# A change to a kernel

A Trainium2 kernel in raw Bass. Each change is traced through the code before it is run; then its result is given, and at the end why.

## The inputs

From the reference program:

~~~python
kernel_name = 'mk_prb_d2_jaxref_r8_bd7df1'
~~~

The reference program's inputs, by name, type and shape:

~~~text
L0_attn_x: float32 [8, 256, 128]
L0_attn_Wq: float32 [128, 128]
L0_attn_bq: float32 [128]
L0_attn_Wk: float32 [128, 128]
L0_attn_bk: float32 [128]
L0_attn_Wv: float32 [128, 128]
L0_attn_bv: float32 [128]
L0_attn_Wo: float32 [128, 128]
L0_attn_bo: float32 [128]
L0_ffn_Wr: float32 [128, 8]
L0_ffn_W1: float32 [8, 128, 512]
L0_ffn_b1: float32 [8, 512]
L0_ffn_W2: float32 [8, 512, 128]
L0_ffn_b2: float32 [8, 128]
L1_attn_Wq: float32 [128, 128]
L1_attn_bq: float32 [128]
L1_attn_Wk: float32 [128, 32]
L1_attn_bk: float32 [32]
L1_attn_Wv: float32 [128, 32]
L1_attn_bv: float32 [32]
L1_attn_Wo: float32 [128, 128]
L1_attn_bo: float32 [128]
L1_ffn_ln_scale: float32 [128]
L1_ffn_ln_bias: float32 [128]
L1_ffn_router_w: float32 [8, 128]
L1_ffn_router_b: float32 [8]
L1_ffn_up_w: float32 [8, 512, 128]
L1_ffn_up_b: float32 [8, 512]
L1_ffn_down_w: float32 [8, 128, 512]
L1_ffn_down_b: float32 [8, 128]
~~~

## The kernel

This version passes the check below. Parts that the changes do not touch are left out, as marked.

~~~python
from contextlib import ExitStack
import numpy as np
import concourse.bass as bass
from concourse import mybir
F32 = mybir.dt.float32
F32R = mybir.dt.float32r
BF16 = mybir.dt.bfloat16
U32 = mybir.dt.uint32
ALU = mybir.AluOpType
ACT = mybir.ActivationFunctionType
AX = mybir.AxisListType
P = 128
NB, T, C = 8, 256, 128
NT = NB * T // P
TPB = T // P
NH, HD = 16, 8
NKV = 4
E0, H0 = 8, 512
CAP = int(T / E0 * 1.25)
NSLOT = E0 * CAP
GCH = [(0, 3), (3, 3), (6, 2)]
E1, H1 = 8, 512
# ... lines 23 to 26 left out
NROW = NTILE * P
GRP = 4
NGRP = (NTILE + GRP - 1) // GRP
SCALE = float(HD) ** -0.5
# ... lines 31 to 38 stand in the diff
CO_I8 = 4 * P + 2 * T
CO_IN = CO_I8 + E0
CO_SEL = CO_IN + CAP
CO_THR = CO_SEL + 4
# ... lines 43 to 49 stand in the diff
CO_LN = CO_RW + E1
CO_UB = CO_LN + 2
NCONST = CO_UB + 2 * (KS + 16) + KS + 4 + 4 + HC
def constants(w):
# ... lines 54 to 62 left out
    for row in range(P):
        i = row % HD
        a, b = (cos, sin) if i < HD // 2 else (sin, cos)
        t[row, CO_C:CO_C + T] = a[i % (HD // 2)]
        t[row, CO_S:CO_S + T] = b[i % (HD // 2)]
# ... lines 68 to 77 stand in the diff
    for a in range(2):
        t[:, CO_BQ + 2 + a] = halves(w["L1_attn_bq"], a)
        t[0:NKV * HD, CO_BQ + 4 + a] = halves(w["L1_attn_bk"], a)
    t[:, CO_B1:CO_B1 + E0 * HC] = w["L0_ffn_b1"].reshape(E0 * HC, P).T
# ... lines 82 to 90 left out
def layer_weights(w):
    q1, k1 = w["L1_attn_Wq"], w["L1_attn_Wk"]
    return [np.concatenate([w["L0_attn_Wq"], w["L0_attn_Wk"], w["L0_attn_Wv"], w["L0_attn_Wo"], w["L0_ffn_Wr"]], axis=1),
            np.concatenate([halves(q1, 0), halves(q1, 1), halves(k1, 0), halves(k1, 1), w["L1_attn_Wv"], w["L1_attn_Wo"]],
# ... lines 95 to 100 stand in the diff
    for t in range(2 * NB + 3):
        a, b, c, d = (divmod(x, NB) if 0 <= x < 2 * NB else None for x in (t, t - 1, t - 2, t - 3))
        g, e = (x if 0 <= x < NB else None for x in (t - 3, t - 4))
        def add(kind, batch, *rest):
            if batch is not None:
                plan.append((kind, *batch, *rest))
        def ffn0(kind, batch, *rest):
            if batch is not None:
                plan.append((kind, 0, batch, *rest))
        def layer1(kind, batch):
# ... lines 111 to 120 stand in the diff
            if t == 1 and u == 0:
                plan += [("cum",), ("keys",)]
            if t == 3 and u == 0:
                plan.append(("rcon",))
# ... lines 125 to 153 stand in the diff
                plan.append(("r1" + "cd"[u],))
            if t == NB + 4 and u == 4:
                plan.append(("rank",))
            if t == NB + 4 and u == 5:
                plan.append(("slots",))
            if t == NB + 4 and u in (5, 8, 11):
                plan += [("scat", i) for i in range(2 * (u // 3 - 1), 2 * (u // 3 - 1) + 2)]
            if t == NB + 5 and u % 3 == 2:
                plan += [("scat", i) for i in range((6, 9, 11, 14, 16)[u // 3], (6, 9, 11, 14, 16)[u // 3 + 1])]
            if NB + 6 <= t < NB + 9 and u % 3 == 2:
                k = 4 * (t - NB - 6) + u // 3
                plan += [("back", i) for i in range(NT * k // 12, NT * (k + 1) // 12)]
            if t == NB + 8 and u in (6, 8):
                plan.append(("yc", u // 2 - 3))
            if t == NB + 9 and u in (0, 2, 4, 6, 7, 9):
                plan.append(("yc", {0: 2, 2: 3, 4: 4, 6: 5, 7: 6, 9: 7}[u]))
            if u == 4:
# ... lines 171 to 200 stand in the diff
            plan.append(("moe",))
    return plan
def nat_unit(v):
    return (0, range(2 * v, 2 * v + 2)) if v < 2 else (1, range(v - 2, v - 1))
UP_BANKS, TURN_BANKS, DOWN_BANKS = ("N0", "N1", "S0"), ("M0", "S1"), ("P0", "M1")
FFN_BANKS = "N0 N1 S0 S1 M0 M1".split()
# ... lines 207 to 256 left out
def build(nc, w, table, wp_d, moe_d, out):
    ctx = ExitStack()
    with ctx:
        def sb(name, shape, dt=F32):
            return ctx.enter_context(nc.sbuf_tensor(name, shape, dt))
        def sem(name):
            return ctx.enter_context(nc.semaphore(name))
        def dram(name, shape):
            return nc.dram_tensor(name, shape, F32, kind="Internal").ap()
        X = sb("X", [P, NT, C])
        XN = sb("XN", [P, NT, C])
        XT = sb("XT", [P, NT * P])
        K = sb("consts", [P, NCONST])
        ident, ones = K[:, CO_ID:CO_ID + P], K[:, CO_ONE:CO_ONE + P]
        cosr, sinr = K[:, CO_C:CO_C + T], K[:, CO_S:CO_S + T]
        identb, maskb, trib, oneb = (sb(n, [P, P], BF16) for n in ("identb", "maskb", "trib", "oneb"))
# ... lines 273 to 282 left out
        b1T, b2T = K[:, CO_B1:CO_B1 + E0 * HC], K[:, CO_B2:CO_B2 + E0]
        upb = K[:, CO_UB:NCONST]
        ucol = [sb(f"ucol{i}", [P, HC]) for i in range(2)]
        d2row = sb("d2row", [E1, C])
        rw, lns, lnb = K[:, CO_RW:CO_RW + E1], K[:, CO_LN:CO_LN + 1], K[:, CO_LN + 1:CO_LN + 2]
# ... lines 288 to 295 left out
        stats2, mv2 = sb("stats2", [P, NT, 6]), sb("mv2", [P, NT, 2])
        rstd2 = sb("rstd2", [P, NT])
        XQ = sb("XQ", [P, 4, T], F32R)
        ROT = [sb(f"ROT{i}", [P, 4, T]) for i in range(2)]
# ... lines 300 to 307 stand in the diff
        rcp = sb("rcp", [P, TPB, NH])
        ON = sb("ON", [P, TPB, C])
        ONT = sb("ONT", [P, T])
# ... lines 311 to 331 left out
        DM = late(6656, TPB * NSLOT).rearrange("p (q e n) -> p q e n", q=TPB, e=E0)
        GM = late(7296, TPB * NSLOT).rearrange("p (q e n) -> p q e n", q=TPB, e=E0)
# ... lines 334 to 346 left out
        E_XT = [late(7168 + P * i, P) for i in range(2)]
        gT = [LATE[0:E1, 7424 + 512 * i:7424 + 512 * (i + 1)] for i in range(2)]
        names = "N0 N1 S0 S1 P0 P1 M0 M1".split()
# ... lines 350 to 356 stand in the diff
        va_ok, zero_ok, ones_ok = sem("va_ok"), sem("zero_ok"), sem("ones_ok")
        mv_ok, rstd_ok, xn_ok, xt_ok = sem("mv_ok"), sem("rstd_ok"), sem("xn_ok"), sem("xt_ok")
        xbo_ok = sem("xbo_ok")
        dstep = sem("dstep")
        pstep = sem("pstep")
        vpea_ok, vpeb_ok = sem("vpea_ok"), sem("vpeb_ok")
        sel_ok, exin_ok, ex_ok, key_ok, gate_ok, lg_ok, xt0_ok = (
            sem(n) for n in ("sel_ok", "exin_ok", "ex_ok", "key_ok", "gate_ok", "lg_ok", "xt0_ok"))
        qhi_ok, qlo_ok, rot_ok, rsub_ok = sem("qhi_ok"), sem("qlo_ok"), sem("rot_ok"), sem("rsub_ok")
        scr_w = sem("scr_w")
# ... lines 367 to 374 stand in the diff
        x1_ok = sem("x1_ok")
        fw_in = [sem(f"fw_in{i}") for i in range(2)]
        up_full, up_free, h_ok, y_full, y_ok = (sem(n) for n in ("up_full", "up_free", "h_ok", "y_full", "y_ok"))
        ys_ok, x2_ok, mvb_ok, rstdb_ok, xnb_ok, ybo_ok = (sem(n) for n in ("ys_ok", "x2_ok", "mvb_ok", "rstdb_ok", "xnb_ok", "ybo_ok"))
        lg1_ok = sem("lg1_ok")
        mvc_ok, rstdc_ok, rc_ok, rcin_ok = sem("mvc_ok"), sem("rstdc_ok"), sem("rc_ok"), sem("rcin_ok")
        g1_ok = sem("g1_ok")
        xs_zero, ew_in = sem("xs_zero"), sem("ew_in")
        selx_ok, slot_ok, home_ok, cum_ok = sem("selx_ok"), sem("slot_ok"), sem("home_ok"), sem("cum_ok")
        scat_w = sem("scat_w")
        xs_in, ys_w = ([sem(f"{n}{i}") for i in range(2)] for n in ("xs_in", "ys_w"))
        back_in = [sem(f"back_in{i}") for i in range(4)]
        et_full, et_ok, ew1_ok, ew2_ok, eu_full, eh_ok, ey_full, ey_ok, eu_in = (
            sem(n) for n in ("et_full", "et_ok", "ew1_ok", "ew2_ok", "eu_full", "eh_ok", "ey_full", "ey_ok", "eu_in"))
        gT_full, gT_ok, b2_full, b2_ok = (sem(n) for n in ("gT_full", "gT_ok", "b2_full", "b2_ok"))
        moe_ok, yc_ok = sem("moe_ok"), sem("yc_ok")
        ucol_ok = sem("ucol_ok")
        xh_ok, xl_ok, wh_ok = sem("xh_ok"), sem("xl_ok"), sem("wh_ok")
        out_sem = sem("out_sem")
        prologue = [("xt", 0)]
        plan = attention_plan()
        def seq(L, b):
            return L * NB + b
        def released(use):
            kind = use[0]
            if kind == "xt":
                return xt0_ok, use[1] + 1
            if kind == "moe":
# ... lines 403 to 409 left out
            L, b, n = use[1], use[2], seq(use[1], use[2])
            if kind == "nat":
                return nm_ok, 12 * n + use[3] + 1
            if kind == "st":
                return exp_ok, 12 * n + 3 * use[3] + use[4] + 1
            if kind == "o":
                return ocp_ok, 2 * n + use[3] + 1
            if kind == "otr":
                return on_ok, 2 * n + use[3] + 1
# ... lines 419 to 425 stand in the diff
                return {"py": ys_ok, "po": x2_ok, "px": xt_ok, "pl": lg1_ok}[kind], b + 1
            return {"ott": (ont_ok, n + 1), "proj": (x1_ok, n + 1), "val": (val_ok, n + 1), "dsm": (xd_ok, b + 1)}[kind]
        def back(L, b, k):
            n = seq(L, b) - k
            return n // NB, n % NB
        before, filled, last_use, count = {}, {}, {}, dict.fromkeys(names, 0)
        def lay(plan):
            for item in plan:
                for n, use in bank_uses(item):
                    if (n, use) in filled:
                        continue
                    before[n, use] = last_use.get(n)
                    last_use[n] = use
                    if use[0] in ("moe", "ffn"):
                        continue
                    if use[0] == "o":
                        filled[n, use] = pv_ok, 4 * seq(use[1], use[2]) + 2 * use[3] + 2
# ... lines 443 to 446 left out
        def await_free(eng, n, use):
            if before[n, use] is not None:
                eng.wait_ge(*released(before[n, use]))
        def await_full(eng, n, use):
            eng.wait_ge(*filled[n, use])
        x_d = w["L0_attn_x"].rearrange("b (q p) c -> p (b q) c", p=P)
        out_d = out.rearrange("b (q p) c -> p (b q) c", p=P)
        def row(name):
            return w[name].rearrange("(a c) -> a c", a=1)
        def down_rows(name, n):
            return row(name).broadcast_to((P, n))
        block = ctx.enter_context(nc.Block())
        @block.sync
        def _(sp):
            sp.dma_start(X[:, 0:4, :], x_d[:, 0:4, :]).then_inc(x0_in, 16)
            sp.dma_start(K[:, 0:P], table[:, 0:P]).then_inc(id_in, 16)
            sp.dma_start(X[:, 4:NT, :], x_d[:, 4:NT, :]).then_inc(x_in, 16)
            def stack(L, b):
                n, s = seq(L, b), seq(L, b) % NSTK
                rows = P if L == 0 else NKV * HD
                xq = XQ[:].bitcast(F32)
                sp.wait_ge(qlo_ok, n + 1)
                sp.dma_start(scr[L][b][0][:, 0:2, :], xq[:, 0:1, :].broadcast_to((P, 2, T))).then_inc(scr_w, 16)
                sp.dma_start(scr[L][b][0][:, 2, :], xq[:, 1, :]).then_inc(scr_w, 16)
# ... lines 471 to 482 stand in the diff
                      .then_inc(stk_in[s], 16)
                    if L == 0:
                        sp.dma_start(stk[rows, KS:, :].rearrange("x (c r) t -> x r c t", r=4)[:, r],
                                     scr[L][b][1].rearrange("(r c d) s t -> r (d s) c t", r=4, d=HD)[r])\
                          .then_inc(stk_in[s], 16)
# ... lines 488 to 503 stand in the diff
                        stack(*item[1:])
                    if item[0] == "mrow":
                        mrow(*item[1:])
            def ffn():
                with sp.Fori(2, E0 - 1, 2) as e0:
                    for i in range(2):
                        sp.wait_ge(y_full, e0 + (i - 1))
                        sp.dma_start(F_W[i][:, 0:H0], w["L0_ffn_W1"][bass.ds(e0 + i, 1)].rearrange("a p n -> (a p) n"))\
                          .then_inc(fw_in[i], 16)
                        sp.dma_start(F_W[i][:, H0:].rearrange("p (m c) -> p m c", m=HC),
                                     w["L0_ffn_W2"][bass.ds(e0 + i, 1)].rearrange("a (m p) c -> p (a m) c", p=P))\
                          .then_inc(fw_in[i], 16)
            def load_group(g):
                n = min(GRP, NTILE - GRP * g)
                if g >= 2:
                    sp.wait_ge(et_full, GRP * (g - 1))
                sp.dma_start(E_X[g % 2][:, 0:n, :],
                             xs[P * GRP * g:P * (GRP * g + n)].rearrange("(j p) c -> p j c", p=P)).then_inc(xs_in[g % 2], 16)
            def store_group(g):
                n = min(GRP, NTILE - GRP * g)
                sp.wait_ge(ey_ok, GRP * g + n)
                sp.dma_start(ysl[P * GRP * g:P * (GRP * g + n)].rearrange("(j p) c -> p j c", p=P),
                             E_Y[g % 2][:, 0:n, :]).then_inc(ys_w[g % 2], 16)
            def moe():
                sp.wait_ge(scat_w, 16 * 2 * NT)
# ... lines 529 to 536 left out
            for e in range(2):
                sp.dma_start(F_W[e][:, 0:H0], w["L0_ffn_W1"][e]).then_inc(fw_in[e], 16)
                sp.dma_start(F_W[e][:, H0:].rearrange("p (m c) -> p m c", m=HC),
                             w["L0_ffn_W2"][e].rearrange("(m p) c -> p m c", p=P)).then_inc(fw_in[e], 16)
            at, to = plan.index(("ffn",)), plan.index(("moe",))
            attention(plan[first:at])
            ffn()
            sp.wait_ge(va_ok, NV)
            sp.dma_start(xs.rearrange("(j p) c -> p j c", p=P), zero[:, None, :].broadcast_to((P, NTILE, C))).then_inc(xs_zero, 16)
# ... lines 546 to 548 left out
            for tc in range(4):
                sp.wait_ge(yc_ok, 2 * tc + 2)
                sp.wait_ge(x1_ok, NB + 2 * tc + 2)
                sp.dma_start(out_d[:, 4 * tc:4 * tc + 4, :], X[:, 4 * tc:4 * tc + 4, :]).then_inc(out_sem, 16)
            sp.wait_ge(out_sem, 64)
        @block.gpsimd
        def _(pool):
            pool.memset(mhalf[:], -0.5).then_inc(pstep, 1)
            def zeros(i):
                pool.memset(STK[i][0:QK_ROWS, KS:, :].bitcast(F32), 0.0).then_inc(zero_ok, 1)
# ... lines 559 to 573 left out
            pool.tensor_tensor(X[:], X[:], bob[0][:, None, :].broadcast_to((P, NT, C)), ALU.add).then_inc(xbo_ok, 1)
# ... lines 575 to 579 left out
            def mask(L, b, g):
                n = 4 * seq(L, b) + g
                pool.wait_ge(exp_ok, 3 * (n + 1))
                diag = [PT[:, g, 0:2, :].rearrange("k r (i q) -> k (r i) q", i=2)[:, :, 0:P],
# ... lines 584 to 588 left out
            def gated(b):
                if b > 0:
                    await_full(pool, "M0", ("gt", 0, b - 1, 1))
                pool.wait_ge(dm_ok, NB + b + 1)
# ... lines 593 to 635 left out
            for item in plan:
# ... lines 637 to 642 left out
                if item[0] == "back":
# ... lines 644 to 652 left out
        @block.scalar
        def _(act):
            act.dma_start(WP[0][:], wp_d[0]).then_inc(w_in, 16)
# ... lines 656 to 665 stand in the diff
                act.activation(XT[:, 512 * i:512 * (i + 1)], bank[n][:], ACT.Copy).then_inc(xt0_ok, 1)
            act.wait_ge(k_in, 16)
            copy_xt0(0)
# ... lines 669 to 674 left out
            def high(L, b):
                n, i = seq(L, b), b % 2
                if n >= 1:
                    act.wait_ge(scr_w, 64 * n)
                if L == 0:
                    await_full(act, "M1", ("qk", L, b))
                    act.activation(XQ[:, 0, :], bank["M1"][:, 0:T], ACT.Identity, bias=bcol[:, 0:1])
                    act.activation(XQ[:, 2, :], bank["M1"][:, T:2 * T], ACT.Identity, bias=bcol[:, 1:2])\
                        .then_inc(qhi_ok, 1)
                else:
                    act.wait_ge(rsub_ok, b + 1)
                    act.activation(XQ[:, 0, :], ROT[i][:, 0, :], ACT.Copy)
                    act.activation(XQ[0:32, 2, :], ROT[i][0:32, 2, :], ACT.Copy).then_inc(qhi_ok, 1)
            def exps(L, b, g, r):
                n, u = 4 * seq(L, b) + g, 3 * g + r
                s = f"S{u % 2}"
                if r == 0 and n >= 4:
# ... lines 692 to 703 stand in the diff
                    await_full(act, "P1", ("otr", *back(L, b, 1), 1))
                p = f"P{h}"
                await_full(act, p, ("o", L, b, h))
                act.activation(OT[:, 512 * h:512 * (h + 1)], bank[p][:], ACT.Copy).then_inc(ocp_ok, 1)
            def copy_ont(L, b):
                n = seq(L, b)
                await_full(act, "P0", ("ott", L, b))
                if n >= 1:
                    await_full(act, "P1", ("proj", *back(L, b, 1)))
                act.activation(ONT[:], bank["P0"][:, 0:T], ACT.Copy).then_inc(ont_ok, 1)
            def copy_xd(b):
                await_full(act, "M0", ("dsm", 0, b))
                act.activation(xd[:, b, :, :].rearrange("c e n -> c (e n)"), bank["M0"][:, 0:NSLOT], ACT.Copy)\
                    .then_inc(xd_ok, 1)
            def copy_gt(b, k):
                if k == 0:
                    await_full(act, "M1", ("gt", 0, b, 0))
                    if b >= 2:
                        await_full(act, f"M{b % 2}", ("po", 1, b - 2))
# ... lines 723 to 725 left out
                else:
                    await_full(act, "M0", ("gt", 0, b, 1))
# ... lines 728 to 730 left out
            def copy_ys(b):
                await_full(act, f"M{b % 2}", ("py", 1, b))
                if b >= 1:
                    await_full(act, f"M{(b - 1) % 2}", ("po", 1, b - 1))
# ... lines 735 to 739 left out
            def copy_xt(b):
                await_full(act, f"M{b % 2}", ("px", 1, b))
                act.activation(XT[:, T * b:T * (b + 1)], bank[f"M{b % 2}"][:, 0:T], ACT.Copy).then_inc(xt_ok, 1)
            def ffn():
                with act.Fori(0, E0 - 1, 2) as e0:
                    for i in range(2):
                        act.activation(ucol[i][:], b1T[:, bass.ds((e0 + i) * HC, HC)], ACT.Copy).then_inc(ucol_ok, 1)
                        act.wait_ge(ucol_ok, e0 + (i + 1))
                        for m in range(HC):
                            act.wait_ge(up_full, HC * (e0 + i) + (m + 1))
                            act.activation(F_H[i][:, NSLOT * m:NSLOT * (m + 1)],
                                           bank[f"{'NS'[m // 2]}{m % 2}"][:, 0:NSLOT], ACT.Relu,
                                           bias=ucol[i][:, m:m + 1]).then_inc(h_ok, 1)
            def expert_weights(e):
                at = expert_home(e)
                act.dma_start(EW[:, at:at + 4, :].rearrange("p a t -> p (a t)"), moe_d[e]).then_inc(ew_in, 16)
            def gate_rows():
                for g in range(4):
# ... lines 758 to 760 left out
                    act.activation(gT[g % 2], bank[f"N{g % 2}"][0:E1, :], ACT.Copy).then_inc(gT_ok, 1)
            def moe():
                gate_rows()
                for j in range(NTILE):
# ... lines 765 to 768 left out
                    for m in range(HC):
                        act.activation(E_H[j % 2][:, P * m:P * (m + 1)], bank[UP_BANKS[j % 3]][:, P * m:P * (m + 1)],
                                       ACT.Gelu, bias=ucol[j % 2][:, m:m + 1]).then_inc(eh_ok, 1)
                act.wait_ge(eh_ok, HC * NTILE)
                act.sem_inc(moe_ok, 1)
            def attention(plan):
                for item in plan:
                    k = item[0]
# ... lines 777 to 788 stand in the diff
                        max_high(*item[1:])
                    if k == "ocp":
                        copy_o(*item[1:])
                    if k == "oev":
# ... lines 793 to 813 left out
        def _(dve):
# ... lines 815 to 860 left out
            def route():
                await_full(dve, "P0", ("lg",))
# ... lines 863 to 873 left out
                dve.tensor_tensor(dlt[:], lg[:], top[:, :, 0:1].broadcast_to((P, NT, E0)), ALU.subtract)\
# ... lines 875 to 878 left out
                dve.tensor_tensor(gate[:], ex[:], rz[:, :, None].broadcast_to((P, NT, E0)), ALU.mult).then_inc(gate_ok, 1)
            def keys():
                await_full(dve, "P1", ("cum",))
                dve.scalar_tensor_tensor(out=key[:].rearrange("p a e -> p (a e)"), in0=bank["P1"][:, 0:NT * E0],
                                         scalar=1.0, in1=sel[:].rearrange("p a e -> p (a e)"),
                                         op0=ALU.add, op1=ALU.mult).then_inc(key_ok, 1)
                dve.wait_ge(key_ok, 1)
# ... lines 886 to 897 stand in the diff
                n, i = seq(L, b), b % 2
                dve.wait_ge(qhi_ok, n + 1)
                if L == 0:
                    for j in range(2):
                        last = dve.scalar_tensor_tensor(out=XQ[:, 2 * j + 1, :], in0=bank["M1"][:, j * T:(j + 1) * T],
                                                        scalar=bcol[:, j:j + 1], in1=XQ[:, 2 * j, :].bitcast(F32),
                                                        op0=ALU.add, op1=ALU.subtract)
                    last.then_inc(qlo_ok, 1)
                else:
                    for j, rows in ((0, P), (2, NKV * HD)):
                        last = dve.tensor_tensor(XQ[0:rows, j + 1, :], ROT[i][0:rows, j, :],
                                                 XQ[0:rows, j, :].bitcast(F32), ALU.subtract)
                    last.then_inc(qlo_ok, 1)
            def rotary(b):
                i = b % 2
                if b >= 2:
                    dve.wait_ge(qlo_ok, NB + b - 1)
                dve.wait_ge(rc_ok, 1)
                for j, (n, rows, col) in enumerate((("M1", P, 2), ("M0", NKV * HD, 4))):
                    await_full(dve, n, ("qk", 1, b))
                    for a, tab in ((0, cosr), (1, sinr)):
                        last = dve.scalar_tensor_tensor(out=ROT[i][0:rows, 2 * j + a, :],
                                                        in0=bank[n][0:rows, a * T:(a + 1) * T],
                                                        scalar=bcol[0:rows, col + a:col + a + 1], in1=tab[0:rows, :],
                                                        op0=ALU.add, op1=ALU.mult)
                last.then_inc(rot_ok, 1)
            def values(L, b):
                n = seq(L, b)
                nk = NH if L == 0 else NKV
                await_full(dve, "M0", ("val", L, b))
# ... lines 928 to 930 left out
                if n >= NV:
                    dve.wait_ge(pv_ok, 4 * (n - NV + 1))
                dve.tensor_tensor(VA[n % NV][:, :, 0:nk, 0:HD],
# ... lines 934 to 943 stand in the diff
                for q in range(TPB):
                    await_full(dve, f"P{q}", ("otr", L, b, q))
                    o = bank[f"P{q}"][:].rearrange("q (h w) -> q h w", w=32)
                    link(dve.reciprocal(rcp[:, q, :, None], o[:, :, HD:HD + 1]))
                    if n >= 1 and q == 0:
                        await_full(dve, "P0", ("ott", *back(L, b, 1)))
                    dve.tensor_tensor(ON[:, q, :].rearrange("q (h d) -> q h d", h=NH), o[:, :, 0:HD],
                                      rcp[:, q, :, None].broadcast_to((P, NH, HD)), ALU.mult).then_inc(on_ok, 1)
            def residual(L, b):
                n = seq(L, b)
                await_full(dve, "P1", ("proj", L, b))
                if L == 0:
                    dve.wait_ge(xbo_ok, 1)
                else:
                    dve.wait_ge(ybo_ok, b + 1)
                    yc = sum(1 for x in plan[:plan.index(("res", 1, b))] if x[0] == "yc")
                    if yc > 0:
                        dve.wait_ge(yc_ok, yc)
                dve.tensor_tensor(X[:, 2 * b:2 * b + 2, :], bank["P1"][:, 0:T].rearrange("q (t c) -> q t c", t=2),
                                  X[:, 2 * b:2 * b + 2, :], ALU.add).then_inc(x1_ok, 1)
            def dispatch(b, again):
                if not again and b > 0:
                    await_full(dve, "M0", ("dsm", 0, b - 1))
                if again:
                    dve.wait_ge(xd_ok, NB)
# ... lines 969 to 974 left out
            def router_constants():
# ... lines 976 to 978 left out
                await_full(dve, "M0", ("rcon",))
                dve.tensor_copy(rc[:, 0, :], bank["M0"][:, 0:E1])
                dve.tensor_tensor(rc[:, 1, :], bank["M0"][:, E1:2 * E1], rbb[:], ALU.add).then_inc(rc_ok, 1)
            def combine(b):
                s = slice(2 * b, 2 * b + 2)
                await_full(dve, f"M{b % 2}", ("po", 1, b))
                dve.wait_ge(x1_ok, b + 1)
# ... lines 986 to 1008 left out
            def logits(b):
# ... lines 1010 to 1012 left out
                await_full(dve, f"M{b % 2}", ("pl", 1, b))
# ... lines 1014 to 1017 left out
                dve.tensor_tensor(ex[:, s, :], bank[f"M{b % 2}"][:, 0:2 * E1].rearrange("p (a e) -> p a e", e=E1), dlt[:, s, :],
                                  ALU.subtract).then_inc(lg1_ok, 1)
# ... lines 1020 to 1037 left out
            def slots():
# ... lines 1039 to 1042 left out
                await_full(dve, "M0", ("rank",))
                dve.tensor_copy(cumt, bank["M0"][:, 0:(NT + 1) * E1].rearrange("p (i e) -> p i e", e=E1)).then_inc(cum_ok, 1)
                dve.wait_ge(cum_ok, 1)
                many = cmp[:, 0:NT, :].rearrange("p j e -> p (j e)").rearrange("p (e j) -> p e j", e=E1)
# ... lines 1047 to 1072 left out
            def moe():
                dve.wait_ge(home_ok, 1)
                dve.wait_ge(ew_in, 16 * E1)
                def weights(j, at):
                    if j >= 2:
                        dve.wait_ge(eu_full, j - 1)
                    dve.tensor_copy(E_W1[j % 2].rearrange("p (a t) -> p a t", a=2), EW[:, bass.ds(at, 2), :]).then_inc(ew1_ok, 1)
                    if j >= 2:
                        dve.wait_ge(eh_ok, HC * (j - 1))
                    dve.tensor_copy(ucol[j % 2][:], upb[:, bass.ds(at, HC)]).then_inc(eu_in, 1)
# ... lines 1083 to 1086 left out
                    dve.tensor_copy(E_W2[j % 2].rearrange("p (a t) -> p a t", a=2), EW[:, bass.ds(at + 2, 2), :]).then_inc(ew2_ok, 1)
                def evict(j):
                    g = j // GRP
                    dve.wait_ge(ey_full, j + 1)
# ... lines 1091 to 1096 stand in the diff
                                             X[:, 4 * g:4 * g + 4, :], ALU.add)
                    last.then_inc(b2_ok, 1)
                for j in range(NTILE):
                    at = dve.value_load(home[0:1, j:j + 1], min_val=expert_home(0), max_val=expert_home(E1 - 1))
                    weights(j, at)
# ... lines 1102 to 1108 left out
            def add_experts(b):
                dve.wait_ge(back_in[b // 2], 16 * 8)
                dve.wait_ge(x1_ok, sum(1 for x in plan[:plan.index(("yc", b))] if x[0] == "res"))
# ... lines 1112 to 1174 left out
        def _(pe):
            mm = pe.matmul
            M0, M1 = bank["M0"], bank["M1"]
# ... lines 1178 to 1192 left out
            def cum():
                await_free(pe, "P1", ("cum",))
# ... lines 1195 to 1201 left out
            def qk(L, b):
                x = XT[:, T * b:T * (b + 1)]
                if L == 0:
                    await_free(pe, "M1", ("qk", L, b))
                    for j in range(2):
                        last = mm(M1[:, T * j:T * (j + 1)], Wqk0[:, j, :], x, start=True, stop=True)
                    last.then_inc(full["M1"], 1)
                else:
                    await_free(pe, "M1", ("qk", L, b))
                    await_free(pe, "M0", ("qk", L, b))
                    pe.wait_ge(f_in, 16 * 5)
                    for j in range(2):
                        last = mm(M1[:, T * j:T * (j + 1)], WqAB[:, j, :], x, start=True, stop=True)
                    last.then_inc(full["M1"], 1)
                    for j in range(2):
                        last = mm(M0[0:32, T * j:T * (j + 1)], WkAB[:, j, :], x, start=True, stop=True)
                    last.then_inc(full["M0"], 1)
            def val(L, b):
                n = C if L == 0 else NKV * HD
                await_free(pe, "M0", ("val", L, b))
                for q in range(TPB):
# ... lines 1223 to 1271 stand in the diff
                bk = f"P{g // 2}"
                if g % 2 == 0:
                    await_free(pe, bk, ("o", L, b, g // 2))
                if g == 0:
# ... lines 1276 to 1278 left out
                for kt in range(2):
                    for c in range(4):
                        head = 4 * g + c if L == 0 else g
                        o = bank[bk][32 * c:32 * c + 32, T * (g % 2) + P * kt:T * (g % 2 + 1)]
# ... lines 1283 to 1294 stand in the diff
                pe.wait_ge(ocp_ok, 2 * n + 2)
                for q in range(TPB):
                    await_free(pe, f"P{q}", ("otr", L, b, q))
                    for g in range(4):
                        last = pe.transpose(bank[f"P{q}"][:, P * g:P * (g + 1)],
                                            OT[:, T * g + P * q:T * g + P * (q + 1)], ident)
                    last.then_inc(full[f"P{q}"], 1)
            def ott(L, b):
                n = seq(L, b)
                await_free(pe, "P0", ("ott", L, b))
                pe.wait_ge(on_ok, 2 * n + 2)
                for q in range(TPB):
                    last = pe.transpose(bank["P0"][:, P * q:P * (q + 1)], ON[:, q, :], ident)
                last.then_inc(full["P0"], 1)
            def proj(L, b):
                n = seq(L, b)
                await_free(pe, "P1", ("proj", L, b))
# ... lines 1312 to 1315 left out
            def dsm(b):
                await_free(pe, "M0", ("dsm", 0, b))
# ... lines 1318 to 1324 left out
            def gt(b, k):
                bk = "M1" if k == 0 else "M0"
                await_free(pe, bk, ("gt", 0, b, k))
                pe.wait_ge(gm_ok, b + 1)
                for j, (e, ne) in enumerate(GCH[:2] if k == 0 else GCH[2:]):
                    at, n = e * CAP, ne * CAP
# ... lines 1331 to 1334 left out
            def rcon():
                await_free(pe, "M0", ("rcon",))
                pe.wait_ge(rcin_ok, 2)
                mm(M0[:, 0:E1], ones, rwS[:], start=True, stop=True)
                mm(M0[:, E1:2 * E1], ones, rwB[:], start=True, stop=True).then_inc(full["M0"], 1)
            def slots_out(b):
                m = f"M{b % 2}"
                await_free(pe, m, ("py", 1, b))
# ... lines 1343 to 1346 left out
            def combine(b):
                m = f"M{b % 2}"
                await_free(pe, m, ("po", 1, b))
# ... lines 1350 to 1355 left out
            def xt(b):
                m = f"M{b % 2}"
                await_free(pe, m, ("px", 1, b))
# ... lines 1359 to 1362 left out
            def logits(b):
                m = f"M{b % 2}"
                await_free(pe, m, ("pl", 1, b))
# ... lines 1366 to 1370 left out
            def rank():
                await_free(pe, "M0", ("rank",))
# ... lines 1373 to 1375 left out
                for i in range(NT):
                    mm(o[:, i + 1:, :], oneb[:], selb[:, i:i + 1, :].broadcast_to((P, NT - i, E1)), start=(i == 0), stop=False,
                       skip_group_check=True)
                mm(o[:, 1:, :], trib[:], selb[:, 1:, :], start=False, stop=True, skip_group_check=True).then_inc(full["M0"], 1)
            def moe():
                for n in MOE_BANKS:
                    await_free(pe, n, ("moe",))
# ... lines 1383 to 1393 left out
                def turn(j):
# ... lines 1395 to 1400 left out
                    pe.transpose(bank[TURN_BANKS[j % 2]][:, 0:P], E_X[j // GRP % 2][:, j % GRP, :], ident).then_inc(et_full, 1)
# ... lines 1402 to 1436 left out
            def ffn():
                for n in FFN_BANKS:
                    await_free(pe, n, ("ffn",))
                pe.wait_ge(xd_ok, NB)
# ... lines 1441 to 1504 left out
~~~

## The check

Each version is built for the chip and then run in the instruction-level simulator with its race detector on. The run must end, and the outputs must be finite and agree with the reference within bounds. A version can fail by a data race, a semaphore race, a deadlock, NaN or inf, wrong values, a read of memory that it has not written, or a refusal by the build. The simulator fills memory that was never written with NaN and refuses most reads of bytes that still belong to an earlier tile.

## Change 1, to the kernel above

~~~diff
--- before.py
+++ after.py
@@ -31,8 +31,8 @@
 NEG = -1e30
 NSTK = 3
 NV = 3
-WARM = [(), ()]
 QK_ROWS, ST_ROWS = 96, 104
+MBLK = 6
 KS = 4
 CO_ID, CO_MASK, CO_TRI, CO_ONE = 0, P, 2 * P, 3 * P
 CO_C, CO_S = 4 * P, 4 * P + T
@@ -43,7 +43,9 @@
 CO_PRE = CO_THR + NT
 CO_J = CO_PRE + E1 * E1
 CO_STEP = CO_J + NTILE
-CO_BQ = CO_STEP + E1
+CO_QM = CO_STEP + E1
+CO_KM = CO_QM + T
+CO_BQ = CO_KM + T
 CO_B1 = CO_BQ + 6
 CO_B2 = CO_B1 + E0 * HC
 CO_RW = CO_B2 + E0
@@ -68,10 +70,19 @@
     t[:, CO_I8:CO_I8 + E0] = np.arange(E0)
     t[:, CO_IN:CO_IN + CAP] = np.arange(1, CAP + 1)
     for r in range(4):
-        t[QK_ROWS + 2 * r:QK_ROWS + 2 * r + 2, CO_SEL + r] = 1.0
+        t[[QK_ROWS + r, QK_ROWS + 4 + r], CO_SEL + r] = 1.0
     t[:, CO_THR:CO_THR + NT] = P * np.arange(NT)
     t[:, CO_PRE:CO_PRE + E1 * E1] = (np.arange(E1)[None, :] < np.arange(E1)[:, None]).reshape(-1)
     t[:, CO_J:CO_J + NTILE] = np.arange(NTILE)
+    for i in range(P):
+        for j in range(-(-P // MBLK)):
+            row, at = ST_ROWS + j, i % MBLK
+            if i // MBLK == j:
+                t[row, [CO_KM + i, CO_KM + P + i]] = 2.0 ** (22 * at - 107)
+                if at < MBLK - 1:
+                    t[row, [CO_QM + i, CO_QM + P + i]] = -2.0 ** (103 - 22 * at)
+            elif i // MBLK < j:
+                t[row, [CO_QM + i, CO_QM + P + i]] = -2.0 ** 124
     home = [expert_home(e) for e in range(E1)]
     t[:, CO_STEP:CO_STEP + E1] = np.append(np.diff(home), 0)
     t[:, CO_BQ], t[:, CO_BQ + 1] = w["L0_attn_bq"], w["L0_attn_bk"]
@@ -95,6 +106,7 @@
                            axis=1)]
 def expert_home(e):
     return (e // 3) * (KS + 16) + KS + 4 + 4 * (e % 3)
+ST_AT = 4
 FFN_AFTER, MOE_AFTER = 2, 13
 def attention_plan():
     plan = []
@@ -111,10 +123,12 @@
             if batch is not None:
                 plan.append((kind, 1, batch))
         for u in range(12):
-            if u == 0:
+            early = t == 0
+            if u == (0 if early else 2):
                 add("qk", a)
+            if a and u == (0 if early else 2 + a[0]):
                 add("hi", a)
-            if a and u == a[0]:
+            if a and u == (0 if early else 3 + a[0]):
                 add("lo", a)
             if t == 0 and u < 2:
                 plan += [("xt", i) for i in ((1,), (2, 3))[u]]
@@ -125,29 +139,41 @@
             if t in (1, 2) and u % 3 == 1:
                 ffn0("disp", 4 * (t - 1) + u // 3)
             add("nat", b, u)
-            add("st", c, u // 3, u % 3)
+            s, v = (c, u - ST_AT) if u >= ST_AT else (d, u + 12 - ST_AT)
+            add("st", s, v // 3, v % 3)
             add("max", b, u)
-            add("exp", c, u // 3, u % 3)
-            if u % 3 == 2:
-                add("msk", c, u // 3)
+            add("exp", s, v // 3, v % 3)
+            if v % 3 == 2:
+                add("msk", s, v // 3)
             if t in (1, 2) and u % 3 == 2:
                 ffn0("dsm", 4 * (t - 1) + u // 3)
                 ffn0("dse", 4 * (t - 1) + u // 3)
             if t in (10, 11) and u % 3 == 0:
                 plan.append(("ew", 4 * (t - 10) + u // 3))
             if u == 0:
+                add("mxt", c)
+                add("mrow", c)
+                add("pv", d, 0)
+            if u == 1:
+                add("pv", d, 1)
+            if u == 2:
+                add("ocp", d, 0)
+            if u == 3:
+                add("pv", d, 2)
+            if u == 4:
                 add("pv", d, 3)
-            if u == 1:
-                add("mxt", c, 1)
-                add("mrow", c, 1)
+            if u == (1 if early else 5):
                 add("stack", a)
+            if u == (2 if early else 5):
+                add("val", a)
+            if u == 5:
                 add("ocp", d, 1)
-            if u == 2:
-                add("val", a)
-            if u == 3:
+            if u == (3 if early else 6):
                 add("vev", a)
+            if u == 7:
                 add("otr", d)
                 add("norm", d)
+            if u == 3:
                 if t == 0:
                     plan += [("lg",), ("route",)]
             if t == NB + 4 and u in (0, 1):
@@ -171,30 +197,22 @@
                 layer1("py", e)
                 ffn0("disp", g)
                 ffn0("gm", g)
-            if u == 5:
-                add("ott", d)
+            if u == 7:
                 layer1("po", e)
-            if u == 6:
-                add("oev", d)
-                add("mxt", b, 0)
-                add("mrow", b, 0)
-            if u == 7:
-                add("proj", d)
             if u == 8:
-                add("res", d)
-                add("pv", c, 0)
                 ffn0("gt", g, 0)
                 ffn0("gte", g, 0)
             if u == 9:
-                add("pv", c, 1)
+                add("ott", d)
                 layer1("px", e)
                 ffn0("gt", g, 1)
                 ffn0("gte", g, 1)
             if u == 10:
-                add("ocp", c, 0)
+                add("oev", d)
                 layer1("pl", e)
             if u == 11:
-                add("pv", c, 2)
+                add("proj", d)
+                add("res", d)
         if t == FFN_AFTER:
             plan.append(("ffn",))
         if t == MOE_AFTER:
@@ -300,8 +318,8 @@
         with ExitStack() as under:
             STK = [under.enter_context(nc.sbuf_tensor(f"STK{i}", [P, KS + 16, T], F32R)) for i in range(NSTK)]
         EW = sb("EW", [P, NSTK * (KS + 16), T])
-        NM = [sb(f"NM{i}", [P, 2, TPB, NH // 2]) for i in range(2)]
-        MS = [sb(f"MS{i}", [NH // 2, 2, T], F32R) for i in range(2)]
+        NM = [sb(f"NM{i}", [P, TPB, NH]) for i in range(2)]
+        MS = sb("MS", [NH, 2, T], F32R)
         PT = sb("PT", [P, 4, 3, 512])
         VA = [sb(f"VA{i}", [P, TPB, NH, 32]) for i in range(NV)]
         OT = sb("OT", [P, 4 * T])
@@ -350,7 +368,7 @@
         bank = {n: ctx.enter_context(nc.psum_tensor(f"ps_{n}", [P, 512], F32)) for n in names}
         scr = [[dram(f"scr{L}_{b}", (2, P, 3, T)) for b in range(NB)] for L in range(2)]
         xs, ysl = dram("xs", (NROW, C)), dram("ysl", (NROW, C))
-        scm = [[[dram(f"scm{L}_{b}_{h}", (NH // 2, 2, T)) for h in range(2)] for b in range(NB)] for L in range(2)]
+        scm = [[dram(f"scm{L}_{b}", (2, NH, T)) for b in range(NB)] for L in range(2)]
         full = {n: sem(f"full_{n}") for n in names}
         x0_in, x_in, k_in, w_in, wo_in, f_in = (sem(n) for n in ("x0_in", "x_in", "k_in", "w_in", "wo_in", "f_in"))
         const_ok, id_in, mv0_ok, rstd0_ok = sem("const_ok"), sem("id_in"), sem("mv0_ok"), sem("rstd0_ok")
@@ -367,8 +385,8 @@
         stk_in = [sem(f"stk_in{i}") for i in range(NSTK)]
         val_ok = sem("val_ok")
         nm_ok, mhi_ok, mlo_ok = sem("nm_ok"), sem("mhi_ok"), sem("mlo_ok")
-        scm_w = [sem(f"scm_w{i}") for i in range(2)]
-        m_in = [[sem(f"m_in{i}{h}") for h in range(2)] for i in range(NSTK)]
+        scm_w = sem("scm_w")
+        m_in = [sem(f"m_in{i}") for i in range(NSTK)]
         exp_ok, mask_ok, pv_ok = sem("exp_ok"), sem("mask_ok"), sem("pv_ok")
         ocp_ok, on_ok, ont_ok = sem("ocp_ok"), sem("on_ok"), sem("ont_ok")
         dm_ok, gm_ok, gt_ok, xd_ok = (sem(n) for n in ("dm_ok", "gm_ok", "gt_ok", "xd_ok"))
@@ -419,7 +437,7 @@
             if kind == "qk":
                 return (qlo_ok, n + 1) if L == 0 else (rot_ok, b + 1)
             if kind == "mxt":
-                return mlo_ok, 2 * n + use[3] + 1
+                return mlo_ok, n + 1
             if kind == "gt":
                 return gt_ok, 2 * b + use[3] + 1
             if kind in ("py", "po", "px", "pl"):
@@ -471,12 +489,13 @@
                 sp.dma_start(scr[L][b][1][0:rows, 0:2, :], xq[0:rows, 2:4, :]).then_inc(scr_w, 16)
                 sp.dma_start(scr[L][b][1][0:rows, 2, :], xq[0:rows, 2, :]).then_inc(scr_w, 16)
                 sp.wait_ge(scr_w, 64 * (n + 1))
+                stk = STK[s][:].bitcast(F32)
                 if n >= NSTK:
                     await_full(sp, "S1", ("st", *back(L, b, NSTK), 3, 2))
+                    sp.dma_start(stk[QK_ROWS:ST_ROWS, 0:KS, :], stk[0:ST_ROWS - QK_ROWS, KS + 1:KS + 2, :]
+                                 .broadcast_to((ST_ROWS - QK_ROWS, KS, T))).then_inc(stk_in[s], 16)
                 else:
                     sp.wait_ge(zero_ok, n + 1)
-                    sp.wait_ge(ones_ok, n + 1)
-                stk = STK[s][:].bitcast(F32)
                 for r in range(4):
                     rows = slice(24 * r, 24 * r + 24)
                     sp.dma_start(stk[rows, 0:KS, :], scr[L][b][0].rearrange("(r c d) s t -> r (d s) c t", r=4, d=HD)[r])\
@@ -488,16 +507,13 @@
                     else:
                         sp.dma_start(stk[rows, KS + r, :], scr[L][b][1][0:NKV * HD].rearrange("(r d) s t -> r (d s) t", d=HD)[r])\
                           .then_inc(stk_in[s], 16)
-            def mrow(L, b, h):
-                n = 2 * seq(L, b) + h
+            def mrow(L, b):
+                n = seq(L, b)
                 sp.wait_ge(mlo_ok, n + 1)
-                sp.dma_start(scm[L][b][h], MS[h][:].bitcast(F32)).then_inc(scm_w[h], 16)
-                sp.wait_ge(scm_w[h], 16 * (seq(L, b) + 1))
-                for p in range(2):
-                    r = 2 * h + p
-                    sp.dma_start(STK[seq(L, b) % NSTK][QK_ROWS + 2 * r:QK_ROWS + 2 * r + 2, 0:KS, :].bitcast(F32),
-                                 scm[L][b][h].rearrange("(p c) s t -> p s c t", p=2)[p])\
-                      .then_inc(m_in[seq(L, b) % NSTK][h], 16)
+                sp.dma_start(scm[L][b].rearrange("s h t -> h s t"), MS[:].bitcast(F32)).then_inc(scm_w, 16)
+                sp.wait_ge(scm_w, 16 * (n + 1))
+                sp.dma_start(STK[n % NSTK][QK_ROWS:ST_ROWS, 0:KS, :].bitcast(F32),
+                             scm[L][b].rearrange("s (r c) t -> (s r) c t", c=KS)).then_inc(m_in[n % NSTK], 16)
             def attention(plan):
                 for item in plan:
                     if item[0] == "stack":
@@ -656,10 +672,14 @@
             act.dma_start(K[:, P:], table[:, P:]).then_inc(k_in, 16)
             act.dma_start(bvb[0][:], down_rows("L0_attn_bv", C)).then_inc(wo_in, 16)
             act.dma_start(bob[0][:], down_rows("L0_attn_bo", C)).then_inc(wo_in, 16)
-            def ones_rows(i):
-                act.activation(STK[i][QK_ROWS:ST_ROWS, KS:, :].rearrange("x (c r) t -> x c r t", r=4),
-                               K[QK_ROWS:ST_ROWS, None, CO_SEL:CO_SEL + 4, None].broadcast_to((ST_ROWS - QK_ROWS, 4, 4, T)), ACT.Copy)\
-                    .then_inc(ones_ok, 1)
+            def constant_rows(i):
+                act.activation(STK[i][QK_ROWS:P, 0:KS, :], K[QK_ROWS:P, None, CO_QM:CO_QM + T].broadcast_to((P - QK_ROWS, KS, T)),
+                               ACT.Copy)
+                for r in range(4):
+                    last = act.activation(STK[i][QK_ROWS:P, KS:, :].rearrange("x (c r) t -> x r c t", r=4)[:, r],
+                                          K[QK_ROWS:P, None, CO_KM:CO_KM + T].broadcast_to((P - QK_ROWS, 4, T)), ACT.Identity,
+                                          bias=K[QK_ROWS:P, CO_SEL + r:CO_SEL + r + 1])
+                last.then_inc(ones_ok, 1)
             def copy_xt0(i):
                 n = f"{'NNSS'[i]}{i % 2}"
                 await_full(act, n, ("xt", i))
@@ -692,12 +712,12 @@
                     act.wait_ge(pv_ok, n - 3)
                 await_full(act, s, ("st", L, b, g, r))
                 act.activation(PT[:, g, r, :], bank[s][:], ACT.Exp, scale=SCALE).then_inc(exp_ok, 1)
-            def max_high(L, b, h):
-                n = 2 * seq(L, b) + h
-                if n >= 2:
-                    act.wait_ge(scm_w[h], 16 * seq(L, b))
-                await_full(act, "M1", ("mxt", L, b, h))
-                act.activation(MS[h][:, 0, :], bank["M1"][0:NH // 2, 0:T], ACT.Copy).then_inc(mhi_ok, 1)
+            def max_high(L, b):
+                n = seq(L, b)
+                if n >= 1:
+                    act.wait_ge(scm_w, 16 * n)
+                await_full(act, "M1", ("mxt", L, b))
+                act.activation(MS[:, 0, :], bank["M1"][0:NH, 0:T], ACT.Copy).then_inc(mhi_ok, 1)
             def copy_o(L, b, h):
                 n = seq(L, b)
                 if n >= 1 and h == 0:
@@ -777,12 +797,12 @@
                     if k == "hi":
                         high(*item[1:])
                         if item[1:] == (0, 0):
-                            ones_rows(0)
+                            constant_rows(0)
                     if k == "xt":
                         copy_xt0(item[1])
                     if k == "lg":
-                        ones_rows(1)
-                        ones_rows(2)
+                        constant_rows(1)
+                        constant_rows(2)
                     if k == "exp":
                         exps(*item[1:])
                     if k == "mrow":
@@ -886,12 +906,12 @@
             def row_max(L, b, u):
                 n = seq(L, b)
                 if u == 0 and n >= 2:
-                    await_full(dve, "M1", ("mxt", *back(L, b, 2), 1))
+                    await_full(dve, "M1", ("mxt", *back(L, b, 2)))
                 h = u // 6
                 qt, slots = nat_unit(u % 6)
                 s = f"N{u % 2}"
                 await_full(dve, s, ("nat", L, b, u))
-                dve.tensor_reduce(NM[b % 2][:, h, qt, :].rearrange("q (p c) -> q c p", p=2)[:, slots[0]:slots[-1] + 1, :],
+                dve.tensor_reduce(NM[b % 2][:, qt, 8 * h:8 * h + 8].rearrange("q (p c) -> q c p", p=2)[:, slots[0]:slots[-1] + 1, :],
                                   bank[s][:].rearrange("q (c p k) -> q c p k", c=len(slots), p=2), AX.X, ALU.max, negate=True)\
                     .then_inc(nm_ok, 1)
             def low(L, b):
@@ -934,10 +954,9 @@
                                   bank["M0"][:, 0:TPB * nk * HD].rearrange("k (t h d) -> k t h d", t=TPB, h=nk),
                                   bvb[L][:, 0:nk * HD].rearrange("k (h d) -> k h d", h=nk)[:, None, :, :]
                                   .broadcast_to((P, TPB, nk, HD)), ALU.add).then_inc(val_ok, 1)
-            def max_low(L, b, h):
-                n = 2 * seq(L, b) + h
-                dve.wait_ge(mhi_ok, n + 1)
-                dve.tensor_tensor(MS[h][:, 1, :], bank["M1"][0:NH // 2, 0:T], MS[h][:, 0, :].bitcast(F32), ALU.subtract)\
+            def max_low(L, b):
+                dve.wait_ge(mhi_ok, seq(L, b) + 1)
+                dve.tensor_tensor(MS[:, 1, :], bank["M1"][0:NH, 0:T], MS[:, 0, :].bitcast(F32), ALU.subtract)\
                     .then_inc(mlo_ok, 1)
             def normalise(L, b):
                 n = seq(L, b)
@@ -1091,6 +1110,7 @@
                     if g >= 2:
                         dve.wait_ge(ys_w[g % 2], 16 * (g // 2))
                     dve.tensor_copy(E_Y[g % 2][:, j % GRP, :], bank[DOWN_BANKS[j % 2]][:, 0:C]).then_inc(ey_ok, 1)
+                dve.wait_ge(x1_ok, sum(1 for x in plan[:plan.index(("moe",))] if x[0] == "res"))
                 for g in range(4):
                     dve.wait_ge(b2_full, g + 1)
                     last = dve.tensor_tensor(X[:, 4 * g:4 * g + 4, :], bank[f"S{g % 2}"][:].rearrange("q (t c) -> q t c", t=4),
@@ -1223,49 +1243,44 @@
                     last = mm(M0[:, n * q:n * (q + 1)], XT[:, T * b + P * q:T * b + P * (q + 1)], Wv[L],
                               start=True, stop=True)
                 last.then_inc(full["M0"], 1)
-            def keep_clock(s):
-                mm(s[:], identb[:], maskb[:, None, :].broadcast_to((P, 4, P)), start=True, stop=True,
-                   skip_group_check=True)
             def k_slots(L, c, r, n):
                 at = KS + (4 * c if L == 0 else 0) + r
                 return slice(at, at + n)
             def nat(L, b, u):
                 h = u // 6
                 qt, slots = nat_unit(u % 6)
-                many, w_ = 2 * len(slots), 256 // len(slots)
+                w_ = 256 // len(slots)
                 s = bank[f"N{u % 2}"]
                 await_free(pe, f"N{u % 2}", ("nat", L, b, u))
                 if u == 0:
+                    pe.wait_ge(ones_ok, min(seq(L, b) + 1, NSTK))
                     pe.wait_ge(stk_in[seq(L, b) % NSTK], stack_in_count(L, b))
-                if u % 12 in WARM[L]:
-                    keep_clock(s)
-                diag = s[:].rearrange("q (h k) -> q h k", h=many)[:, :, w_ - P:w_]
-                mm(diag, identb[:], maskb[:, None, :].broadcast_to((P, many, P)), start=True, stop=False,
-                   skip_group_check=True)
                 stk = STK[seq(L, b) % NSTK]
+                q, k = slice(P * qt, P * (qt + 1)), slice(w_ - P, w_)
                 for i, c in enumerate(slots):
-                    last = mm(s[:, 2 * w_ * i:2 * w_ * (i + 1)], stk[0:QK_ROWS, c, P * qt:P * (qt + 1)],
-                              stk[0:QK_ROWS, k_slots(L, c, 2 * h, 2), 0:w_], start=False, stop=True, skip_group_check=True)
+                    o = s[:, 2 * w_ * i:2 * w_ * (i + 1)].rearrange("q (h k) -> q h k", h=2)
+                    if qt > 0:
+                        mm(o[:, :, 0:P], stk[0:QK_ROWS, c, q], stk[0:QK_ROWS, k_slots(L, c, 2 * h, 2), 0:P], start=True, stop=True)
+                    last = mm(o[:, :, k], stk[:, c, q], stk[:, k_slots(L, c, 2 * h, 2), k], start=True, stop=True)
                 last.then_inc(full[f"N{u % 2}"], 1)
             def stack_in_count(L, b):
-                return 128 * (seq(L, b) // NSTK + 1)
+                return 128 + 144 * (seq(L, b) // NSTK)
             def m_in_count(L, b):
-                return 32 * (seq(L, b) // NSTK + 1)
+                return 16 * (seq(L, b) // NSTK + 1)
             def st(L, b, g, r):
                 u = 3 * g + r
                 s = bank[f"S{u % 2}"]
                 await_free(pe, f"S{u % 2}", ("st", L, b, g, r))
-                if r == 0 and g % 2 == 0:
-                    pe.wait_ge(m_in[seq(L, b) % NSTK][g // 2], m_in_count(L, b))
+                if r == 0 and g == 0:
+                    pe.wait_ge(m_in[seq(L, b) % NSTK], m_in_count(L, b))
                 slots = range(2 * r, 2 * r + 2) if r < 2 else range(KS)
                 n = 512 // len(slots)
                 stk = STK[seq(L, b) % NSTK]
                 kt = 0 if r < 2 else 1
-                rows = slice(0, QK_ROWS + 4 * (g // 2 + 1))
                 m = 1 if L == 0 else len(slots)
                 for i, c in list(enumerate(slots))[::m]:
-                    last = mm(s[:, n * i:n * (i + m)], stk[rows, k_slots(L, c, g, 1), P * kt:P * (kt + 1)],
-                              stk[rows, c:c + m, T - n:T], start=True, stop=True)
+                    last = mm(s[:, n * i:n * (i + m)], stk[0:ST_ROWS, k_slots(L, c, g, 1), P * kt:P * (kt + 1)],
+                              stk[0:ST_ROWS, c:c + m, T - n:T], start=True, stop=True)
                 last.then_inc(full[f"S{u % 2}"], 1)
             def pv(L, b, g):
                 n = seq(L, b)
@@ -1283,12 +1298,12 @@
                         pr = PT[:, g, c // 2, T * (c % 2):T * (c % 2 + 1)] if kt == 0 else PT[:, g, 2, P * c:P * (c + 1)]
                         last = mm(o, va[:, kt, head, :], pr, start=(kt == 0), stop=(kt == 1))
                 last.then_inc(pv_ok, 1)
-            def mxt(L, b, h):
+            def mxt(L, b):
                 n = seq(L, b)
-                await_free(pe, "M1", ("mxt", L, b, h))
-                pe.wait_ge(nm_ok, 12 * n + 6 * (h + 1))
+                await_free(pe, "M1", ("mxt", L, b))
+                pe.wait_ge(nm_ok, 12 * n + 12)
                 for q in range(TPB):
-                    last = pe.transpose(M1[0:8, P * q:P * (q + 1)], NM[b % 2][:, h, q, :], ident)
+                    last = pe.transpose(M1[0:NH, P * q:P * (q + 1)], NM[b % 2][:, q, :], ident)
                 last.then_inc(full["M1"], 1)
             def otr(L, b):
                 n = seq(L, b)
~~~

### Trace

1. The diff, in order.
- Constants: `WARM` goes, `MBLK = 6`, new `CO_QM`, `CO_KM` (T columns each), `CO_SEL` rows remapped, mask powers on rows 104 and up.
- Plan: `ST_AT = 4`; qk, hi, lo, st, exp, msk, mxt, mrow, pv, ocp, stack, val, vev, otr, norm, po, ott, oev, proj, res move.
- `NM`, `MS`, `scm`, `scm_w`, `m_in` lose the half index; `released` for mxt becomes `mlo_ok, n + 1`.
- Stack: reset DMA for rows 96:104; the `ones_ok` wait goes. One `mrow` per batch.
- `constant_rows` replaces `ones_rows`; max_high, row_max, max_low reshaped.
- MoE on DVE gains an `x1_ok` wait.
- PE: nat without the identity mask matmul, st on 104 rows, new counts, mxt on 16 rows.

2. Space. Two table sections add 2 * 256 * 4 = 2048 B per partition. `MS` goes from two tiles of 2048 B to one, saving 2048 B. `NM` keeps 32 floats per buffer. The net is zero.

3. Does the mask fit and stay finite? ceil(128/6) = 22 rows, 104 to 125, within 128. Each key has one nonzero KM row, 2^(22at-107), from 2^-107 to 2^3. A later block gives -2^124 times that: from -2^17 to -2^127, which is finite in fp32. In one block, query at a and key at k give -2^(22(k-a)-4): k = a+1 gives -2^18, k = a gives -0.0625, k < a is negligible. A query at 5 has no entry in its own block and needs none. The -0.0625 only shifts the row maximum, which cancels in softmax, because `st` reads only rows 0:104. Powers of two are exact. No NaN or overflow follows.

4. Does `nat` cover its bank? Units 0 and 1: qt = 0, two slots, w_ = 128, k = 0:128, each output 2*128 columns, 512 in all. Units 2 to 5: qt = 1, w_ = 256; the first matmul fills 0:128 of each half and the second 128:256. Each is start and stop, with nothing accumulating across them. By the Trainium skill's PSUM page, `first_mm` clears bits and not data, so the earlier half survives.

5. Who writes rows 96:128 before nat reads all 128? `constant_rows` writes slots 0:KS from QM and slots KS: from KM plus the SEL bias. Rows 96:104 of QM and KM are not set by the printed table code; the initial fill of the table is left out. The removed `ones_ok` wait moved to nat: `pe.wait_ge(ones_ok, min(seq + 1, NSTK))`, values 1, 2, 3, 3. Stack DMAs touch rows 0:96 only for n < 3, disjoint from the ACT write. ACT start 96 with 32 partitions is in range, and the table input sits on the same partitions. Closed.

6. Is row 96:104 of Q zero again at reuse? For n >= 3 the DMA copies `stk[0:8, KS + 1]`. Slot KS+1 has r = 1, whose K data goes to rows 24:48 only, in both layers, so rows 0:8 keep the pool's zeros. The stack's later writes to rows 0:24 use r = 0 slots and do not meet this source. The reset follows `await_full` on S1 of st n-3, the last reader. Its count: 8 DMAs = 128 at first, then 144 each; n = 3 gives 272, n = 15 gives 848, matching `stack_in_count`.

7. Maximum layout. row_max puts head 8h+4p+c at that column. mxt transposes [128,16] into M1[0:16]. The scm read `(s r) c t` puts head 4r+c in row 96+4s+r, slot c; the strides 4096 and 1024 merge exactly. SEL sets rows 96+r and 100+r for slot r. These agree, high and low parts included. `mrow` writes after `mlo_ok` n+1, which follows nm_ok 12n+12, so all nat reads of Q rows are done. `m_in` is 16 per batch, and `MS` is reused after `scm_w` 16n. Closed.

8. Do the rings still hold? At step t: stack a at u=5 reuses the buffer of d, whose st v=8..11 runs at u=0..3. VA: vev a at u=6 waits pv_ok 4(n-2), met by pv d 3 at u=4. PT: exp of c at u=4 waits for pv of d group 0, issued at u=0. NM: row_max b waits for mxt two back, issued at the previous t. All precede in the plan.

9. Is any plan wait circular? pv 2 at u=3 needs exp v=8 (u=0); pv 3 at u=4 needs msk v=11 (u=3). P0: o at u=0, ocp u=2, otr u=7, ott u=9. P1: o at 3 and 4, ocp 5, otr 7, proj and res 11. M0: py u=4, val u=5, vev u=6, po u=7. M1: mxt u=0, qk u=2, gt u=8. At t = 12 rank is at u=4, val u=5 waits for cum_ok from slots at u=5, and vev follows at u=6. For layer 1, qk u=2, hi 3, lo 4 come in that order; the pool's rsub dispatch is left out. No cycle in the printed lines.

10. `EW` overlays STK, and st of (0,7) now runs into t=10. Does an expert DMA hit live K? Experts sit in slots 8 to 19 of STK[e//3]. Sequence 7 is buffer 1, experts 3 to 5; expert 3 is issued by ACT at t=10, u=9, after ACT took exp v=11 at u=3, which awaits PE's matmul. Expert 0 at t=10, u=0 meets buffer 0, whose sequence 6 ended at t=9, u=3. Layer 1's K and the reset source use slots 4 to 7 only. Closed by ACT's own awaits.

11. Late residual. combine e at u=7 waits x1_ok b+1, supplied by res at t-1, u=11. The moe add to X would follow res on DVE closely; the new wait is for 8 + 3 = 11 residuals by t=13, exactly those before it. The last res (1,7) is at t=18, and output waits x1_ok 16. Closed.

12. Across the ffn and moe blocks PT groups 0 to 2 are now live. Aliases of the late and FFN buffers are partly left out; no printed line shows an overlap with PT. The riskiest new access is nat's full 128-row read, closed by the ones_ok wait and the reset counted in stk_in. The forecast is a pass, with residual risk in the hidden overlays and dispatch.

Verdict before the run: it passes the check (chance of passing: 77 in 100).

### Result

The version passed the check. It also gave the right result on a Trainium2 chip.

## Why change 1 passed

A near version failed with a data race:

~~~text
RaceCondition: Single-core race (core 0)
READ(X) without proper synchronization with prior op WRITE(X) which is DVE instruction #616, but this READ is only synchronized with DVE instructions through #615.
Prior Instruction I-3364 : DVE TensorTensor wait:S[ybo_ok]>=3 out=[dt.float32@X_set+512:[[2048, 128], [1, 256]]] in=[dt.float32@ps_P1_set:[[512, 128], [1, 256]], dt.float32@X_set+512:[[2048, 128], [1, 256]]] op=AluOpType.add  update:S[x1_ok]++1
Current Instruction I-3370 : DVE TensorTensor wait:S[b2_full]>=2 out=[dt.float32@X_set+512:[[2048, 128], [1, 512]]] in=[dt.float32@ps_S1_set:[[512, 128], [1, 512]], dt.float32@X_set+512:[[2048, 128], [1, 512]]] op=AluOpType.add  update:S[b2_ok]++1
~~~

From that version to this one:

~~~diff
--- before.py
+++ after.py
@@ -1111,4 +1111,5 @@
                         dve.wait_ge(ys_w[g % 2], 16 * (g // 2))
                     dve.tensor_copy(E_Y[g % 2][:, j % GRP, :], bank[DOWN_BANKS[j % 2]][:, 0:C]).then_inc(ey_ok, 1)
+                dve.wait_ge(x1_ok, sum(1 for x in plan[:plan.index(("moe",))] if x[0] == "res"))
                 for g in range(4):
                     dve.wait_ge(b2_full, g + 1)
~~~

The weak place is the batch-end order. `add("res", d)` moved from `u == 8` to `u == 11`, after that unit's `add("max", b, u)`. At t = 13 the residual of batch (1,2) is therefore the last attention item on DVE before `("moe",)`. Its output, `X[:, 2 * b:2 * b + 2, :]`, is X[:, 4:6]. In the moe block, g = 1 reads and rewrites X[:, 4:8].

The near version lacks only `dve.wait_ge(x1_ok, ...)`. Its message names exactly this pair: I-3364 (`ybo_ok>=3`, so b = 2, at X+512) and I-3370 (`b2_full>=2`, so g = 1, also at X+512). DVE was synchronized only through #615, while the residual is #616. The `b2_full` wait concerns the PE result and did not cover the residual.

The added wait counts `res` items before `moe`: t = 3 to 13 gives 11, which is the value that I-3364's own increment produces (8 + 2 + 1). In the old order, DVE work at units 9 to 11 followed the residual, and later waits on it likely covered the write.

The deciding rule comes from the message and the Trainium skill's VectorE page: program order and the DRAIN do not make a same-engine read-after-write safe; a semaphore does.

The trace in hindsight. The forecast was right. Step 11 decided it: it placed the moe add to X close behind the residual and recounted the new wait as 11 residuals by t = 13, which fits the near version's pair. It did not name batch (1,2) against g = 1, and step 12 ranked the 128-row `nat` read as riskiest instead. The recounts hold: 272 and 848 for `stk_in`, -2^17 to -2^127 for the mask, 22 mask rows.

Step 5 rested on the left-out table fill, step 9 on the left-out pool dispatch, and step 12 on left-out overlays. The passing check settles these doubts for the simulator, and the chip run gave the right result as well.

To carry over. When a schedule change makes a write the last item of its engine before a block that updates the same tensor, look for a semaphore wait that counts that very write, even on the same VectorE queue, and recompute its value from the new plan.
